# A change to a kernel

A Trainium2 kernel in raw Bass. Each change is traced through the code before it is run; then its result is given, and at the end why.

## The inputs

From the reference program:

~~~python
kernel_name = 'mk_gnn_ffn_d2_gnn_r16_11a3be'
~~~

The reference program's inputs, by name, type and shape:

~~~text
x: float32 [3125, 256]
src: int32 [53125]
dst: int32 [53125]
L0_gnn_Wq: float32 [256, 256]
L0_gnn_bq: float32 [256]
L0_gnn_Wk: float32 [256, 256]
L0_gnn_bk: float32 [256]
L0_gnn_Wv: float32 [256, 256]
L0_gnn_bv: float32 [256]
L0_gnn_Wp: float32 [256, 256]
L0_gnn_bp: float32 [256]
L0_gnn_ln_g: float32 [256]
L0_gnn_ln_b: float32 [256]
L0_gnn_W1: float32 [1024, 256]
L0_gnn_b1: float32 [1024]
L0_gnn_W2: float32 [256, 1024]
L0_gnn_b2: float32 [256]
L0_ffn_Wg: float32 [256, 8]
L0_ffn_bg: float32 [8]
L0_ffn_W1: float32 [8, 256, 1024]
L0_ffn_b1: float32 [8, 1024]
L0_ffn_W2: float32 [8, 1024, 256]
L0_ffn_b2: float32 [8, 256]
L1_gnn_W1: float32 [256, 512]
L1_gnn_a_src1: float32 [4, 128]
L1_gnn_a_dst1: float32 [4, 128]
L1_gnn_b1: float32 [512]
L1_gnn_W2: float32 [512, 512]
L1_gnn_a_src2: float32 [4, 128]
L1_gnn_a_dst2: float32 [4, 128]
L1_gnn_b2: float32 [512]
L1_gnn_W3: float32 [512, 256]
L1_gnn_a_src3: float32 [1, 256]
L1_gnn_a_dst3: float32 [1, 256]
L1_gnn_b3: float32 [256]
L1_gnn_M1: float32 [256, 256]
L1_gnn_mb1: float32 [256]
L1_gnn_M2: float32 [256, 128]
L1_gnn_mb2: float32 [128]
L1_gnn_M3: float32 [128, 256]
L1_gnn_mb3: float32 [256]
L1_ffn_Wr: float32 [256, 8]
L1_ffn_br: float32 [8]
L1_ffn_ln_g: float32 [8, 256]
L1_ffn_ln_b: float32 [8, 256]
L1_ffn_W1: float32 [8, 256, 1024]
L1_ffn_b1: float32 [8, 1024]
L1_ffn_W2: float32 [8, 1024, 256]
L1_ffn_b2: float32 [8, 256]
~~~

## The kernel

This version passes the check below. Parts that the changes do not touch are left out, as marked.

~~~python
from contextlib import ExitStack
import numpy as np
import concourse.bass as bass
from concourse import mybir
F32, BF16, I32, U32 = mybir.dt.float32, mybir.dt.bfloat16, mybir.dt.int32, mybir.dt.uint32
ALU = mybir.AluOpType
ACT = mybir.ActivationFunctionType
AX = mybir.AxisListType
P = 128
N, C, EDGES = 3125, 256, 53125
TILES = -(-N // P)
LAST = N - (TILES - 1) * P
PAIRS = -(-EDGES // (2 * P))
ITEMS = PAIRS + TILES - 1
SUBS = 2 * ITEMS
SUBP = -(-SUBS // P) * P
BLK = SUBP // P
GB = PAIRS // 2
# ... lines 19 to 22 left out
EXPERTS = 8
GROUP = 2 * P
SLOTS_X = (2 * N + EXPERTS * (GROUP - 1)) // GROUP
# ... lines 26 to 31 stand in the diff
        self.eng, self.sem, self.base, self.local, self.per, self.start, self.turns = eng, sem, 0, 0, None, 0, 0
    def loop(self, turns, per):
        self.start, self.per, self.turns = self.base + self.local, per, turns
# ... lines 35 to 50 left out
def apart(ph, eng):
    eng.sem_inc(ph.passes, 1)
def ready(t, slots=2):
    return t + slots + 1
def free(t):
    return t + 1
# ... lines 57 to 62 left out
def staggered(eng, n, steps, order=None, unrolled=False):
# ... lines 64 to 82 left out
def ringed(eng, n, ring, steps):
# ... lines 84 to 96 left out
    for r in range(ring):
        turn(n - ring, n // ring - 1, r, ring)
class Kit:
# ... lines 100 to 106 stand in the diff
        self.iota_row = sb("iota_row", [P, 256], F32)
        self.iota_p = sb("iota_p", [P, 1], F32)
        self.x = sb("x", [P, TILES, C], F32)
        self.h = sb("h", [P, TILES, TABW], F32)
        self.acc = sb("acc", [P, TILES, ACCW], F32)
        self.item_tile = sb("item_tile", [1, ITEMS + 8], I32)
        self.src_of = sb("src_of", [P, SUBP], I32)
        self.dst_in = sb("dst_in", [P, SUBP], F32)
        self.src_hi = sb("src_hi", [P, SUBP], F32)
        self.is_last = sb("is_last", [P, SUBP], F32)
        self.dst_rows = dram("dst_rows", [SUBP, P], BF16)
        self.src_rows = dram("src_rows", [SUBP, P], BF16)
# ... lines 119 to 126 stand in the diff
        return self.ctx.enter_context(self.nc.sbuf_tensor(name, shape, dt))
    def dram(self, name, shape, dt):
        return self.nc.dram_tensor(name, shape, dt, kind="Internal").ap()
class Phase:
    def __init__(self, k, name):
        self.k, self.name, self.ctx, self.sems = k, name, ExitStack(), []
        self.passes = self.sem("passes")
# ... lines 134 to 139 left out
    def sem(self, name):
        self.sems.append(self.k.nc.alloc_semaphore(name=f"{self.name}_{name}"))
        return self.sems[-1]
    def sb(self, name, shape, dt=F32):
        return self.ctx.enter_context(self.k.nc.sbuf_tensor(f"{self.name}_{name}", shape, dt))
    def block(self):
        return self.ctx.enter_context(self.k.nc.Block())
# ... lines 147 to 151 left out
        cleared, base, link = ph.sem("cleared"), ph.sem("base"), ph.sem("link")
        loaded = [ph.sem(f"loaded{g}") for g in range(TILES // 5)]
        m = Moments(k, ph, k.x, 1e-5, rstd, shift)
        block = ph.block()
        @block.gpsimd
        def _(pool):
            nc.gpsimd.memset(k.x[:, TILES - 1, :], 0.0).then_inc(cleared, 1)
            nc.gpsimd.iota(k.iota_row[:], pattern=[[1, 256]], base=0, channel_multiplier=0,
                           allow_small_or_imprecise_dtypes=True).then_inc(base, 1)
            nc.gpsimd.iota(k.iota_p[:], pattern=[[0, 1]], base=0, channel_multiplier=1,
                           allow_small_or_imprecise_dtypes=True).then_inc(base, 1)
# ... lines 163 to 175 left out
        def _(act):
            m.roots(act)
        @block.sync
        def _(sp):
            for g in range(TILES // 5):
                n = 5 if g < TILES // 5 - 1 else 4
                sp.dma_start(k.x[:, 5 * g:5 * g + n, :],
                             k.ins["x"][5 * g * P:(5 * g + n) * P, :].rearrange("(t p) c -> p t c", p=P)).then_inc(loaded[g], 16)
            sp.wait_ge(cleared, 1)
            sp.dma_start(k.x[0:LAST, TILES - 1, :], k.ins["x"][(TILES - 1) * P:N, :]).then_inc(loaded[-1], 16)
            sp.wait_ge(loaded[-1], 32)
def phase_items(k):
    nc = k.nc
    tail = EDGES - (PAIRS - 1) * 2 * P
# ... lines 190 to 209 left out
        block = ph.block()
        kb = [(0, P), (P, ITEMS - P)]
        @block.gpsimd
        def _(pool):
            nc.gpsimd.memset(dst_i[:], NOWHERE).then_inc(filled, 1)
            nc.gpsimd.memset(src_i[:], 0).then_inc(filled, 1)
            nc.gpsimd.iota(iota_k[:], pattern=[[1, ITEMS]], base=0, channel_multiplier=0,
                           allow_small_or_imprecise_dtypes=True).then_inc(iotas, 1)
            nc.gpsimd.iota(lim[:], pattern=[[P, TILES - 1]], base=P, channel_multiplier=0,
                           allow_small_or_imprecise_dtypes=True).then_inc(iotas, 1)
# ... lines 220 to 316 left out
    def __init__(self, k, ph, src, eps, rstd, shift):
        self.k, self.src, self.eps, self.rstd, self.shift = k, src, eps, rstd, shift
        self.stats, self.mv, self.both = ph.sb("stats", [P, 5, 6]), ph.sb("mv", [P, 5, 2]), ph.sb("both", [P, TILES, 2])
        self.var_ready, self.root_ready = ph.sem("var_ready"), ph.sem("root_ready")
# ... lines 321 to 335 left out
def phase_norm(k, name, src, eps, rstd, shift):
    nc = k.nc
    group = 5
    with Phase(k, name) as ph:
        m = Moments(k, ph, src, eps, rstd, shift)
        link = ph.sem("link")
        block = ph.block()
        @block.vector
        def _(dve):
# ... lines 345 to 347 left out
            with dve.Fori(0, turns) as g:
# ... lines 349 to 357 left out
                c.full()
            c.over()
            m.finish(dve, v, c)
# ... lines 361 to 367 stand in the diff
        staged_tile = ph.sb("staged_tile", [P, 2, kb * P])
        turned_tile = ph.sb("turned_tile", [P, 2, kb * P])
        loaded = ph.sem("loaded")
# ... lines 371 to 376 stand in the diff
        block = ph.block()
# ... lines 378 to 385 stand in the diff
                    sp.wait_ge(act_taken, ready(last))
                sp.dma_start(dst, src).then_inc(stored, 16)
            if loads:
                sp.wait_ge(loaded, 16 * len(loads))
            if stores:
                sp.wait_ge(stored, 16 * len(stores))
        @block.vector
        def _(dve):
# ... lines 394 to 399 left out
            def stage_step(t, slot):
                dve.wait_ge(turned, free(t))
                cs.at(t)
                stage(ph, t, slot, staged_tile[:, slot, :], cs).then_inc(staged, 1)
                cs.full()
            def evac_step(t, slot):
                dve.wait_ge(made, ready(t))
                ce.at(t)
                evac(ph, t, slot, pso[slot], ce).then_inc(taken, 1)
                ce.full()
# ... lines 410 to 418 stand in the diff
            def copy_step(t, slot):
                act.wait_ge(turned, ready(t))
                act.wait_ge(made, free(t))
                nc.scalar.copy(turned_tile[:, slot, :], pst[slot][:, 0:kb * P]).then_inc(copied, 1)
            def exp_step(t, slot):
                act.wait_ge(ph.capped, t + 1)
                act.activation(ph.buf[exps][:, slot, :], ph.buf[exps][:, slot, :], ACT.Exp).then_inc(ph.exped, 1)
            def evac_step(t, slot):
                act.wait_ge(made, ready(t))
# ... lines 428 to 463 left out
def row(buf, t, a, b):
    return buf[:, bass.ds(t, 1), a:b].rearrange("p a c -> p (a c)")
def tile_stores(table, src, width):
    out = []
    for g in range(0, TILES, 5):
        out.append((g + 4, table[g * P:(g + 5) * P, 0:width].rearrange("(t p) c -> p t c", p=P), src[:, g:g + 5, 0:width]))
    return out
# ... lines 471 to 478 left out
        sb=[("wq", [P, 2, C], F32), ("wkv", [P, 2, 2 * C], F32), ("bq", [P, C], F32), ("bkv", [P, 2 * C], F32)],
        loads=[("wq", weights(a["L0_gnn_Wq"])), ("wkv", weights(a["L0_gnn_Wkv"])),
               ("bq", wide(a["L0_gnn_bq"])), ("bkv", wide(a["L0_gnn_bkv"]))],
        stores=tile_stores(k.kv_table, k.acc, 2 * C))
def load_batches(sp, used, credits, tables, row_in, between=lambda: None):
    def load(b, slot):
        for table, tile in tables:
# ... lines 486 to 490 left out
        for slot in range(2):
            sp.wait_ge(used, i * 8 + (4 * slot + 4 + credits))
            load(2 * i + (2 + slot), slot)
def phase_attention_edges(k):
    nc = k.nc
    RING = 8
    S = 4
# ... lines 498 to 504 stand in the diff
        hot = ph.sb("hot", [P, S, 2 * P])
# ... lines 506 to 512 stand in the diff
            ph.sem(s) for s in ("hot_t_made", "q_made", "multiplied", "reduced", "clipped", "exped", "hot_made",
                                "weighted", "summed", "added"))
        link_a, link_h = ph.sem("link_a"), ph.sem("link_h")
        psq, pso = k.ps[0:S], k.ps[S:2 * S]
        block = ph.block()
        @block.sync
        def _(sp):
# ... lines 520 to 539 stand in the diff
            act.sem_inc(exped, S)
            act.sem_inc(hot_made, S)
            def one_hot_t(t, r, i):
                act.wait_ge(row_in[r // 4], (i + 1) * 16)
                act.wait_ge(q_made, free(t))
# ... lines 545 to 569 left out
        def _(pe):
# ... lines 571 to 580 left out
            def sums(t, r, i):
# ... lines 582 to 588 left out
                mm.then_inc(summed, 1)
            ringed(pe, ITEMS, RING, [q_of_edges, None, None, None, None, sums])
        @block.vector
        def _(dve):
            v = nc.vector
            v.memset(one_col[:], 1.0).then_inc(consts, 1)
# ... lines 595 to 602 stand in the diff
                dve.wait_ge(reduced, t + S - 1)
                v.tensor_tensor(prod[:, r % 2, :], psq[r % S][:, 0:2 * C], rows[:, r, :, 0:C], ALU.mult).then_inc(multiplied, 1)
            def reduce(t, r, i):
                dve.wait_ge(multiplied, ready(t, S))
                dve.wait_ge(exped, free(t))
# ... lines 608 to 612 left out
            def weigh(t, r, i):
                dve.wait_ge(summed, free(t))
                dve.wait_ge(exped, ready(t, S))
                e = out_rows[:, r % S, :, C:W].rearrange("p s (h o) -> p s h o", o=1).to_broadcast([P, 2, HEADS0, HD0])
                v.tensor_tensor(out_rows[:, r % S, :, 0:C].rearrange("p s (h d) -> p s h d", d=HD0),
                                rows[:, r, :, C:2 * C].rearrange("p s (h d) -> p s h d", d=HD0), e, ALU.mult
                                ).then_inc(weighted, 1)
# ... lines 620 to 633 stand in the diff
def phase_attention_out(k, rstd, shift):
    nc, a = k.nc, k.ins
    def stage(ph, t, slot, dst, c):
# ... lines 637 to 655 left out
        self.rows, self.turned = ph.sb("rows", [P, 2, 2, C]), ph.sb("turned", [P, 2, 2, GROUP])
# ... lines 657 to 663 left out
def ffn_tensor(k, f, pe, n, wait_rows, wait_up, wait_down, multi, first, tail=GROUP):
# ... lines 665 to 702 left out
    staggered(pe, n, [turn, up, down], unrolled=not multi)
def turned_copy(k, f, dve, n, of, tail=GROUP):
# ... lines 705 to 710 left out
        ps = k.ps[slot]
# ... lines 712 to 720 left out
def ffn_scalar(k, f, act, n, expert, tail=GROUP, unrolled=False):
# ... lines 722 to 740 left out
    groups, tail = -(-TILES // 2), P if TILES % 2 else GROUP
# ... lines 742 to 747 left out
        block = ph.block()
        loads = [(b1_rows[:], a["L0_gnn_b1"].rearrange("(j q) -> j q", q=P)),
                 (f.w1[:, 0], a["L0_gnn_W1"].rearrange("(p b) n -> p b n", b=2)),
                 (f.w2[:, 0], a["L0_gnn_W2"].rearrange("(j q) n -> q j n", q=P)),
                 (b2[:], wide(a["L0_gnn_b2"])),
                 (ln_g[:], a["L0_gnn_ln_g"].rearrange("(p b) -> p b", b=2)),
                 (ln_b[:], a["L0_gnn_ln_b"].rearrange("(p b) -> p b", b=2))]
        @block.sync
        def _(sp):
            for dst, src in loads:
                sp.dma_start(dst, src).then_inc(f.weights_in, 16)
            sp.wait_ge(f.weights_in, 16 * len(loads))
        @block.tensor
        def _(pe):
            def turn_biases():
                pe.wait_ge(f.weights_in, 16 * len(loads))
                nc.tensor.transpose(k.ps[7][:, 0:HID // P], b1_rows[:], k.ident[0:HID // P, 0:HID // P]).then_inc(f.biases_turned, 1)
                pe.wait_ge(f.biases_turned, 2)
            ffn_tensor(k, f, pe, groups, lambda e, t, s: e.wait_ge(f.rows_ready, ready(t)),
                       lambda e, t, s: None, lambda e, t, s: None, False, turn_biases, tail)
        @block.scalar
        def _(act):
            act.wait_ge(f.biases_turned, 1)
            act.copy(f.b1[:, 0, :], k.ps[7][:, 0:HID // P]).then_inc(f.biases_turned, 1)
            act.wait_ge(f.biases_turned, 2)
            ffn_scalar(k, f, act, groups, lambda t: lambda j: f.b1[:, 0, j:j + 1], tail, True)
# ... lines 774 to 801 left out
    def __init__(self, k, ctx, name):
        def sb(n, shape, dt):
            return ctx.enter_context(k.nc.sbuf_tensor(f"{name}_{n}", shape, dt))
        self.logits = sb("logits", [P, TILES, EXPERTS], F32)
        self.share = sb("share", [P, TILES, 2], F32)
        self.slot_in = sb("slot_in", [P, HALVES], I32)
        self.slot_out = sb("slot_out", [P, HALVES], I32)
        self.expert = sb("expert", [P, 64], I32)
# ... lines 810 to 821 left out
def phase_route(k, name, r):
    nc = k.nc
    TE = TILES * EXPERTS
    CHUNK = 10
    with Phase(k, name) as ph:
        hot = ph.sb("hot", [P, 2, TILES, EXPERTS])
# ... lines 828 to 830 left out
        both, incl, pos, tmp = (ph.sb(n, [P, TILES, EXPERTS]) for n in ("both", "incl", "pos", "tmp"))
# ... lines 832 to 842 left out
        node, pick, empty = (ph.sb(n, [P, HALVES]) for n in ("node", "pick", "empty"))
        tile_i, tile_f = ph.sb("tile_i", [P, HALVES], I32), ph.sb("tile_f", [P, HALVES])
        of_tile = ph.sb("of_tile", [P, 2, 64])
        link, diff, exped, masked, counted, named, found = (ph.sem(s) for s in ("link", "diff", "exped", "masked", "counted", "named", "found"))
        zeroed = ph.sem("zeroed")
        block = ph.block()
        @block.scalar
        def _(act):
            act.wait_ge(diff, 1)
            act.activation(e2[:], r1[:], ACT.Exp).then_inc(exped, 1)
# ... lines 853 to 955 left out
        scale, offset = ph.sb("scale", [P, EXPERTS, 2]), ph.sb("offset", [P, EXPERTS, 2])
        drained = [ph.sem(f"drained{s}") for s in range(2)]
        shared_in = ph.sem("shared_in")
        block = ph.block()
        shared = 3 if norm else 1
# ... lines 961 to 985 left out
        def _(pe):
            def turn_biases():
                pe.wait_ge(f.weights_in, 16)
                nc.tensor.transpose(k.ps[7][:, 0:EXPERTS * HID // P], b1_rows[:],
                                    k.ident[0:EXPERTS * HID // P, 0:EXPERTS * HID // P]).then_inc(f.biases_turned, 1)
                pe.wait_ge(f.biases_turned, 2)
            ffn_tensor(k, f, pe, SLOTS_X, rows_there, up_there, down_there, True, turn_biases)
# ... lines 993 to 1018 left out
            def gather(t, slot):
                if t >= 2:
                    pool.wait_ge(f.turns, free(t))
                for s in range(2):
                    nc.gpsimd.indirect_dma_start(f.rows[:, slot, s, :], None, k.normed,
                                                 bass.IndirectOffsetOnAxis(ap=r.slot_in[:, 2 * t + s:2 * t + s + 1], axis=0)
                                                 ).then_inc(f.rows_in[slot], 16)
# ... lines 1026 to 1040 left out
        added, link, stored = ph.sem("added"), ph.sem("link"), ph.sem("stored")
        m = None if last else Moments(k, ph, k.x, 1e-5, rstd, shift)
        block = ph.block()
# ... lines 1044 to 1078 left out
        def _(act):
            if m:
                m.roots(act)
# ... lines 1082 to 1090 left out
        def sb(n, shape):
            return ctx.enter_context(k.nc.sbuf_tensor(f"span_{n}", shape, BF16))
# ... lines 1093 to 1095 left out
        self.tail = sb("tail", [P, BLK, P])
# ... lines 1097 to 1100 left out
def phase_spans(k, s, layers):
# ... lines 1102 to 1108 left out
    for w, vecs, wa in layers:
        parts.append((w, vecs, wa, take(w.shape[0] // P, w.shape[1]), take(2, w.shape[1])))
    prod = take(1, 512)
    with Phase(k, "spans") as ph:
        key, off = ph.sb("key", [P, BLK, P]), ph.sb("off", [P, BLK, P])
        first_next = ph.sb("first_next", [P, BLK])
        first, last_ = ph.sb("first", [4, SUBP + 1]), ph.sb("last", [4, SUBP + 1])
# ... lines 1116 to 1118 left out
        block = ph.block()
# ... lines 1120 to 1179 left out
        def _(pe):
            pe.wait_ge(flagged, 1)
            for b in range(BLK):
# ... lines 1183 to 1196 stand in the diff
    @staticmethod
    def buffers(k, ctx, heads):
# ... lines 1199 to 1220 stand in the diff
    HT = H * TILES
    with Phase(k, f"gat{g.n}_scores") as ph:
        rows = ph.sb("rows", [P, 2, 2, 4 * 256], BF16)
        hot = ph.sb("hot", [P, 4, 2, 256], BF16)
# ... lines 1225 to 1232 left out
        block = ph.block()
        bank, dst_bank = k.ps[0:4], k.ps[4:8]
        @block.sync
        def _(sp):
            load_batches(sp, hots, 4, [(k.src_rows, rows[:, 0]), (k.dst_rows, rows[:, 1])], row_in)
# ... lines 1238 to 1271 left out
        def _(act):
            act.sem_inc(dst_taken, 4)
            def take(t, r, i):
                act.wait_ge(made, ready(t, 4))
                act.copy(g.of_dst[:, :, bass.ds(2 * t, 2)],
                         dst_bank[r % 4][:, 0:4 * H].rearrange("p (s h) -> p h s", s=2)).then_inc(dst_taken, 1)
            ringed(act, ITEMS, RING, [take])
        @block.vector
        def _(dve):
# ... lines 1281 to 1301 left out
            def mask(t, r, i):
                dve.wait_ge(hots, ready(t, 4))
                dve.wait_ge(made, ready(t, 4))
                dve.wait_ge(picks, free(t))
# ... lines 1306 to 1308 left out
            def pick(t, r, i):
                dve.wait_ge(masked, ready(t, 4))
# ... lines 1311 to 1327 stand in the diff
                for b in range(BLK):
                    mm = nc.tensor.transpose(k.ps[h][:, b * P:(b + 1) * P], g.of_src[:, h, b * P:(b + 1) * P], k.ident[:])
                mm.then_inc(turned, 1)
            for way, (data, col) in enumerate(((run, P - 1), (back, 0))):
# ... lines 1332 to 1334 left out
                mm.then_inc(ends_in, 1)
                pe.wait_ge(carried, way + 1)
                for b in range(BLK):
                    mm = nc.tensor.transpose(k.ps[5][:, b * H:(b + 1) * H], into[0:H, b * P:(b + 1) * P], k.ident[0:H, 0:H])
                mm.then_inc(cins, 1)
            pe.wait_ge(passed, 1)
            for h in range(H):
# ... lines 1342 to 1357 stand in the diff
                dve.wait_ge(turned, h + 1)
                c(v.tensor_tensor(flat(back[:, h]), k.ps[h][:, 0:SUBP], flat(s.in_item[:]), ALU.add))
# ... lines 1360 to 1386 left out
            for h in range(H):
                for b in range(BLK):
                    c.mark(v.scalar_tensor_tensor(back[:, h, b, :], s.tail[:, b, :], cin[:, b, h:h + 1], back[:, h, b, :],
# ... lines 1390 to 1396 stand in the diff
                c(v.tensor_tensor(g.last_max[:, :, h], top[:, h, 0:SUBS], k.is_last[:, 0:SUBS], ALU.mult))
            c(v.tensor_copy(g.last_max[:, :, H], k.is_last[:, 0:SUBS]))
            c(v.tensor_tensor(top, top, al_d, ALU.add))
            c(v.scalar_tensor_tensor(top, top, 0.2, top, ALU.mult, ALU.max))
            c(v.tensor_tensor(z, g.of_src[:], al_d, ALU.add))
# ... lines 1402 to 1502 stand in the diff
        alone = ph.sb("alone", [P, 1, TILES])
        top, e = (ph.sb(n, [P, 4, TILES])[:, 0:H, :] for n in ("top", "e"))
        link, shifted, exped = ph.sem("link"), ph.sem("shifted"), ph.sem("exped")
        block = ph.block()
        @block.scalar
        def _(act):
            act.wait_ge(shifted, 1)
            act.activation(g.own[:], e, ACT.Exp).then_inc(exped, 1)
        @block.vector
        def _(dve):
# ... lines 1513 to 1521 stand in the diff
            c(v.tensor_tensor(e, al_s, al_d, ALU.add))
            c(v.scalar_tensor_tensor(e, e, 0.2, e, ALU.mult, ALU.max))
# ... lines 1524 to 1538 stand in the diff
        for h in range(H):
            last = v.scalar_tensor_tensor(dst[:, h * D:(h + 1) * D], part[:, slot, h * D:(h + 1) * D], g.inv[:, h, bass.ds(t, 1)],
                                          ph.buf["bias"][:, h * D:(h + 1) * D], ALU.mult, ALU.add)
        return last
    return stage
def elu_attended(k, g):
# ... lines 1545 to 1552 stand in the diff
    def divide(ph, t, slot):
        part = ph.buf["part"][:, slot, :]
        ph.dve.wait_ge(ph.summed, t + 1)
        for h in range(H):
            cols = slice(h * D, (h + 1) * D)
            last = v.scalar_tensor_tensor(part[:, cols], part[:, cols], g.inv[:, h, bass.ds(t, 1)],
                                          ph.buf["bias"][:, cols], ALU.mult, ALU.add)
        last.then_inc(ph.divided, 1)
# ... lines 1561 to 1568 left out
def phase_mlp(k, g):
    nc, a = k.nc, k.ins
    HIDDEN2 = a["L1_gnn_M2"].shape[1]
    def relu_to_h(width):
        def evac(ph, t, slot, ps, c):
            tmp = ph.buf["tmp"]
            c(nc.vector.tensor_tensor(tmp[:, slot, :], ps[0][:, 0:width], ph.buf["mb"][:], ALU.add))
            return nc.vector.tensor_scalar(row(k.h, t, 0, width), tmp[:, slot, :], 0.0, None, ALU.max)
        return evac
    def stage_h(width):
        def stage(ph, t, slot, dst, c):
            return nc.vector.tensor_copy(dst, row(k.h, t, 0, width))
        return stage
    def add_to_x(ph, t, slot, ps, c):
        tmp = ph.buf["tmp"]
        c(nc.vector.tensor_tensor(tmp[:, slot, :], ps[0][:, 0:C], ph.buf["mb"][:], ALU.add))
# ... lines 1585 to 1591 stand in the diff
                loads=[("w", weights(a["L1_gnn_M2"])), ("mb", wide(a["L1_gnn_mb2"]))])
    phase_dense(k, "mlp3", 1, [("w", C)], stage_h(HIDDEN2), 0, add_to_x, 1, sb=bufs(1, C),
                loads=[("w", weights(a["L1_gnn_M3"])), ("mb", wide(a["L1_gnn_mb3"]))])
def attention_layers(k, rstd, shift):
    a = k.ins
    heads, width = a["L1_gnn_a_src1"].shape
    with ExitStack() as ctx:
        s = Spans(k, ctx)
        buf = Gat.buffers(k, ctx, heads)
        layers = []
        for n in (1, 2, 3):
            w, vecs = a[f"L1_gnn_W{n}"], (a[f"L1_gnn_a_src{n}"], a[f"L1_gnn_a_dst{n}"])
# ... lines 1604 to 1616 stand in the diff
            loads = [("bias", wide(a[f"L1_gnn_b{n}"]))]
        phase_mlp(k, g)
# ... lines 1619 to 1659 left out
~~~

## The check

Each version is built for the chip and then run in the instruction-level simulator with its race detector on. The run must end, and the outputs must be finite and agree with the reference within bounds. A version can fail by a data race, a semaphore race, a deadlock, NaN or inf, wrong values, a read of memory that it has not written, or a refusal by the build. The simulator fills memory that was never written with NaN and refuses most reads of bytes that still belong to an earlier tile.

## Change 1, to the kernel above

~~~diff
--- before.py
+++ after.py
@@ -26,6 +26,7 @@
 PICKS = 2 * TILES
 HALVES = SLOTS_X * GROUP // P
 TABW = 516
+ROOM = TILES * TABW
 ACCW = 524
 class Chain:
     def __init__(self, eng, sem):
@@ -100,7 +101,8 @@
     def __init__(self, nc, ctx, ins, out):
         self.nc, self.ctx, self.ins, self.out = nc, ctx, ins, out
         sb, dram = self.sb, self.dram
-        self.ps = [ctx.enter_context(nc.psum_tensor(f"ps{i}", [P, 512], F32)) for i in range(8)]
+        self.psum = ctx.enter_context(nc.psum_tensor("ps", [P, 8, 512], F32))
+        self.ps = [self.psum[:, i, :] for i in range(8)]
         self.ident = sb("ident", [P, P], F32)
         self.ones = sb("ones", [P, P], F32)
         self.before = sb("before", [P, P], F32)
@@ -119,8 +121,8 @@
         self.key_rows = dram("key_rows", [SUBP + 1, P], F32)
         self.off_rows = dram("off_rows", [SUBP, P], F32)
         self.kv_table = dram("kv_table", [TILES * P, 512], F32)
-        self.h_table = dram("h_table", [TILES * P, TABW], F32)
-        self.h_table3 = dram("h_table3", [TILES * P, 257], F32)
+        self.h_table = dram("h_table", [TILES * P, 512], F32)
+        self.h_table3 = dram("h_table3", [TILES * P, C], F32)
         self.normed = dram("normed", [TILES * P, C], F32)
         self.picked_out = dram("picked_out", [PICKS * P + SLOTS_X * GROUP, C], F32)
     def sb(self, name, shape, dt):
@@ -361,7 +363,7 @@
         @block.scalar
         def _(act):
             m.roots(act)
-def phase_dense(k, name, kb, outs, stage, per_stage, evac, per_evac, loads=(), sb=(), stores=(), exps=None, evac_act=None, ahead=None):
+def phase_dense(k, name, kb, outs, stage, per_stage, evac, per_evac, loads=(), sb=(), stores=(), exps=None, evac_act=None, ahead=None, fetch=None):
     nc = k.nc
     with Phase(k, name) as ph:
         ph.buf = {n: ph.sb(n, shape, dt) for n, shape, dt in sb}
@@ -371,6 +373,7 @@
         staged, turned, copied, made, taken, act_taken = (
             ph.sem(s) for s in ("staged", "turned", "copied", "made", "taken", "act_taken"))
         link_s, link_e, stored = ph.sem("link_s"), ph.sem("link_e"), ph.sem("stored")
+        ph.fetched = [ph.sem(f"fetched{g}") for g in range(TILES // 5)]
         ph.capped, ph.exped, ph.summed, ph.divided = (ph.sem(s) for s in ("capped", "exped", "summed", "divided"))
         pst = [k.ps[0], k.ps[1]]
         pso = [[k.ps[2 + s * len(outs) + j] for j in range(len(outs))] for s in range(2)]
@@ -378,8 +381,16 @@
         nload = 0
         @block.sync
         def _(sp):
+            def fetch_rows(g):
+                sp.dma_start(k.h[:, 5 * g:5 * g + 5, 0:fetch.W],
+                             fetch.table[5 * g * P:5 * (g + 1) * P, :].rearrange("(t p) c -> p t c", p=P)).then_inc(ph.fetched[g], 16)
+            if fetch:
+                fetch_rows(0)
             for dst, src in loads:
                 sp.dma_start(ph.buf[dst][:] if isinstance(dst, str) else dst, src).then_inc(loaded, 16)
+            if fetch:
+                for g in range(1, TILES // 5):
+                    fetch_rows(g)
             for last, dst, src in stores:
                 sp.wait_ge(taken, ready(last))
                 if evac_act:
@@ -410,9 +421,9 @@
             ph.dve = dve
             if ahead:
                 first, second = (lambda t, slot, f=f: f(ph, t, slot) for f in ahead)
-                staggered(dve, TILES, [first, second, stage_step, None, evac_step], [2, 4, 1, 0])
+                staggered(dve, TILES, [first, second, stage_step, None, evac_step], [2, 4, 1, 0], unrolled=bool(fetch))
             else:
-                staggered(dve, TILES, [stage_step, None, evac_step])
+                staggered(dve, TILES, [stage_step, None, evac_step], unrolled=bool(fetch))
         @block.scalar
         def _(act):
             act.sem_inc(copied, 2)
@@ -498,7 +509,6 @@
     W = C + HEADS0
     with Phase(k, "edges0") as ph:
         rows = ph.sb("rows", [P, RING, 2, 2 * C])
-        index = ph.sb("index", [P, RING, 2], I32)
         dst_row = ph.sb("dst_row", [P, 2, 4 * 256], BF16)
         minus_p, one_col, warm = ph.sb("minus_p", [P, 1]), ph.sb("one_col", [P, 1]), ph.sb("warm", [P, 1])
         hot_t = ph.sb("hot_t", [P, S, 256])
@@ -506,7 +516,7 @@
         prod = ph.sb("prod", [P, 2, 2 * C])
         score = ph.sb("score", [P, S, 2 * HEADS0])
         out_rows = ph.sb("out_rows", [P, S, 2, W])
-        cleared, consts, indexed = ph.sem("cleared"), ph.sem("consts"), ph.sem("indexed")
+        cleared, consts = ph.sem("cleared"), ph.sem("consts")
         gathered = [ph.sem(f"gathered{r}") for r in range(RING)]
         row_in = [ph.sem(f"row_in{s}") for s in range(2)]
         hot_t_made, q_made, multiplied, reduced, clipped, exped, hot_made, weighted, summed, added = (
@@ -520,20 +530,16 @@
             load_batches(sp, hot_t_made, S, [(k.dst_rows, dst_row)], row_in)
         @block.gpsimd
         def _(pool):
-            def gather(t, r, i):
-                pool.wait_ge(indexed, t + 1)
-                apart(ph, pool)
+            for t in range(ITEMS):
+                r = t % RING
+                if t >= RING:
+                    pool.wait_ge(weighted, S + t - RING + 1)
                 for s in range(2):
                     nc.gpsimd.indirect_dma_start(rows[:, r, s, :], None, k.kv_table,
-                                                 bass.IndirectOffsetOnAxis(ap=index[:, r, s:s + 1], axis=0)
+                                                 bass.IndirectOffsetOnAxis(ap=k.src_of[:, 2 * t + s:2 * t + s + 1], axis=0)
                                                  ).then_inc(gathered[r], 16)
-                if isinstance(t, int) and t == 1:
+                if t == 1:
                     nc.gpsimd.memset(k.acc[:, :, 0:W], 0.0).then_inc(cleared, 1)
-            for r in range(RING):
-                gather(r, r, 0)
-            with pool.Fori(1, ITEMS // RING) as i:
-                for r in range(RING):
-                    gather(i * RING + r, r, i)
         @block.scalar
         def _(act):
             act.sem_inc(hot_t_made, S)
@@ -595,8 +601,6 @@
             v.tensor_scalar(minus_p[:], k.iota_p[:], -1.0, None, ALU.mult).then_inc(consts, 1)
             for s in (multiplied, reduced, clipped, weighted, added):
                 dve.sem_inc(s, S)
-            def stage_index(t, r):
-                v.tensor_copy(index[:, r, :], k.src_of[:, bass.ds(2 * t, 2)]).then_inc(indexed, 1)
             def multiply(t, r, i):
                 dve.wait_ge(gathered[r], (i + 1) * 32)
                 dve.wait_ge(q_made, ready(t, S))
@@ -620,14 +624,11 @@
             def add(t, r, i):
                 n = dve.value_load(k.item_tile[0:1, bass.ds(t, 1)], min_val=0, max_val=TILES - 1)
                 dve.wait_ge(weighted, ready(t, S))
-                stage_index(t + RING, r)
                 dve.wait_ge(summed, ready(t, S))
                 dve.wait_ge(cleared, 1)
                 dve.wait_ge(added, t + S)
                 v.tensor_tensor(row(k.acc, n, 0, W), row(k.acc, n, 0, W), pso[r % S][:, 0:W], ALU.add
                                 ).then_inc(added, 1)
-            for r in range(RING):
-                stage_index(r, r)
             ringed(dve, ITEMS, RING, [multiply, reduce, clip, weigh, add])
 def item_rows(table, t, n):
     return table[bass.ds(2 * t, 2 * n), :].rearrange("s e -> (s e)").rearrange("(a c) -> a c", a=1).to_broadcast([P, n * 256])
@@ -1183,14 +1184,16 @@
                 mm = nc.tensor.transpose(k.ps[0][:, b * P:(b + 1) * P], same[:, b, :], k.ident[:])
             mm.then_inc(turned, 1)
 class Gat:
-    def __init__(self, buf, n, heads, width, table):
+    def __init__(self, k, buf, n, heads, width, table):
         self.n, self.H, self.D, self.table = n, heads, width, table
-        self.W = heads * (width + 1)
+        self.W = heads * width
         self.of_node = buf["of_node"][:, 0:2 * heads, :]
         self.of_src = buf["of_src"][:, 0:heads, :]
         self.of_dst = buf["shared"][:, 0:2 * heads * SUBP].rearrange("p (h e) -> p h e", e=SUBP)
-        ring = 8 if heads == 1 else 4
-        self.rows = buf["shared"][:, 0:ring * 2 * self.W].rearrange("p (r s w) -> p r s w", s=2, w=self.W)
+        self.tail = 2 * heads + 1
+        self.sums = buf["shared"][:, 0:SUBS * self.tail].rearrange("p (s w) -> p s w", w=self.tail)
+        self.ring = ROOM // (2 * self.W)
+        self.rows = k.h[:].rearrange("p t w -> p (t w)")[:, 0:self.ring * 2 * self.W].rearrange("p (r s w) -> p r s w", s=2, w=self.W)
         self.last_max = buf["last_max"][:, :, 0:heads + 1]
         self.own = buf["own"][:, 0:heads, :]
         self.inv = buf["inv"][:, 0:heads, :]
@@ -1199,22 +1202,18 @@
         shapes = {"of_node": [P, 2 * heads, TILES], "of_src": [P, heads, SUBP], "shared": [P, max(2 * heads * SUBP, 8 * ACCW)],
                   "last_max": [P, SUBS, heads + 1], "own": [P, heads, TILES], "inv": [P, heads, TILES]}
         return {n: ctx.enter_context(k.nc.sbuf_tensor(f"gat_{n}", s, F32)) for n, s in shapes.items()}
-def phase_gat_dense(k, g, kb, w, wa, ahead, stage, sb, loads):
+def phase_gat_dense(k, g, kb, w, wa, ahead, stage, sb, loads, fetch):
     nc = k.nc
     H, D = g.H, g.D
-    def node(t):
-        return k.h[:, bass.ds(t, 1), 0:g.W].rearrange("p a (h d) -> p (a h) d", d=D + 1)
     def evac(ph, t, slot, ps, c):
         v = nc.vector
-        apart(ph, c.eng)
-        v.tensor_copy(node(t)[:, :, D], k.ones[:, 0:H])
         return v.tensor_copy(g.of_node[:, :, bass.ds(t, 1)].rearrange("p h a -> p (h a)"), ps[1][:, 0:2 * H])
     def evac_act(t, ps):
-        return nc.scalar.copy(node(t)[:, :, 0:D], ps[0][:, 0:H * D].rearrange("p (h d) -> p h d", d=D))
+        return nc.scalar.copy(row(k.h, t, 0, g.W), ps[0][:, 0:g.W])
     phase_dense(k, f"gat{g.n}", kb, [("w", H * D), (wa, 2 * H)], stage, 0, evac, 0,
                 sb=sb + [("w", [P, kb, H * D], F32)], loads=loads + [("w", weights(w))],
                 exps="neg" if ahead else None, evac_act=evac_act, ahead=ahead,
-                stores=tile_stores(g.table, k.h, g.W))
+                stores=tile_stores(g.table, k.h, g.W), fetch=fetch)
 def phase_gat_scores(k, g):
     nc, H = k.nc, g.H
     RING = 8
@@ -1311,17 +1310,34 @@
                 v.tensor_reduce(g.of_src[:, :, bass.ds(2 * t, 2)].rearrange("p h s -> p s h"), picked[:, r % 2], AX.X, ALU.add
                                 ).then_inc(picks, 1)
             ringed(dve, ITEMS, RING, [one_hots, None, mask, pick])
-def phase_gat_softmax(k, g, s):
-    nc, H = k.nc, g.H
-    with Phase(k, f"gat{g.n}_softmax") as ph:
-        run, back = ph.sb("run", [P, H, BLK, P]), ph.sb("back", [P, H, BLK, P])
+def phase_gat_edges(k, g, s):
+    nc, H, D, W = k.nc, g.H, g.D, g.W
+    RING, BATCH, BANKS_, TAILS, LAG = g.ring, 4, 7, 14, 5
+    FULL = W + g.tail
+    by_act = H // 2
+    by_dve = H - by_act
+    with Phase(k, f"gat{g.n}_edges") as ph:
+        work = ph.sb("work", [P, 2, H, BLK, P])
+        run, back = work[:, 0], work[:, 1]
         ends, into = ph.sb("ends", [4, SUBP]), ph.sb("into", [4, SUBP])
         cin = ph.sb("cin", [P, BLK, H])
         turned, masked, scanned, ends_in, carried, cins, passed, back_out, taken, shifted, exped, link = (
             ph.sem(n) for n in ("turned", "masked", "scanned", "ends_in", "carried", "cins", "passed", "back_out", "taken",
                                 "shifted", "exped", "link"))
-        z = back[:].rearrange("p h b e -> p h (b e)")
+        z = back.rearrange("p h b e -> p h (b e)")
+        hot = work[:].rearrange("p a h b e -> p (a h b e)")[:, 0:6 * BATCH * P] if H > 1 else ph.sb("hot", [P, 6 * BATCH * P])[:]
+        hot = hot.rearrange("p (g i e) -> p g i e", g=3, i=2 * BATCH)
+        nought = ph.sb("nought", [P, 1])
+        gathered = [ph.sem(f"gathered{r}") for r in range(RING)]
+        marked, weighed, scaled, summed, added, tailed, cleared, noughts = (
+            ph.sem(n) for n in ("marked", "weighed", "scaled", "summed", "added", "tailed", "cleared", "noughts"))
         block = ph.block()
+        def heads(t, h0, h1):
+            return g.rows[:, t % RING, :, h0 * D:h1 * D].rearrange("p s (h d) -> p s h d", d=D)
+        def rows_sum(t):
+            return k.ps[t % BANKS_][:, 0:W]
+        def tail_sum(t):
+            return k.ps[BANKS_][:, t % TAILS * 16:t % TAILS * 16 + g.tail]
         @block.tensor
         def _(pe):
             for h in range(H):
@@ -1342,16 +1358,51 @@
                 for b in range(BLK):
                     mm = nc.tensor.transpose(k.ps[h][:, b * P:(b + 1) * P], back[:, h, b, :], k.ident[:])
                 mm.then_inc(back_out, 1)
+            pe.wait_ge(tailed, 1)
+            for t in range(ITEMS):
+                if t % BATCH == 0:
+                    pe.wait_ge(marked, t // BATCH + 1)
+                pe.wait_ge(weighed, t + 1)
+                if by_act:
+                    pe.wait_ge(scaled, t + 1)
+                if t >= BANKS_:
+                    pe.wait_ge(added, t - BANKS_ + 1)
+                for e in range(2):
+                    one_hot = hot[:, t // BATCH % 3, t % BATCH * 2 + e, :]
+                    nc.tensor.matmul(rows_sum(t), one_hot, g.rows[:, t % RING, e, :], start=(e == 0), stop=(e == 1))
+                    mm = nc.tensor.matmul(tail_sum(t), one_hot, g.sums[:, 2 * t + e, :], start=(e == 0), stop=(e == 1))
+                mm.then_inc(summed, 1)
         @block.gpsimd
         def _(pool):
-            nc.gpsimd.memset(k.acc[:, :, 0:g.W + H + 1], 0.0)
+            for t in range(ITEMS):
+                r = t % RING
+                if t >= RING:
+                    pool.wait_ge(summed, t - RING + 1)
+                for e in range(2):
+                    nc.gpsimd.indirect_dma_start(g.rows[:, r, e, :], None, g.table,
+                                                 bass.IndirectOffsetOnAxis(ap=k.src_of[:, 2 * t + e:2 * t + e + 1], axis=0)
+                                                 ).then_inc(gathered[r], 16)
         @block.scalar
         def _(act):
+            act.wait_ge(noughts, 1)
+            act.copy(k.acc[:, :, 0:FULL], nought[:].rearrange("p (t a) -> p t a", t=1).to_broadcast([P, TILES, FULL])
+                     ).then_inc(cleared, 1)
             act.wait_ge(shifted, 1)
-            act.activation(g.of_src[:], z, ACT.Exp).then_inc(exped, 1)
+            act.activation(g.sums[:, :, 0:H], z[:, :, 0:SUBS].rearrange("p h s -> p s h"), ACT.Exp).then_inc(exped, 1)
+            act.copy(g.sums[:, :, H:g.tail], g.last_max[:]).then_inc(tailed, 1)
+            act.wait_ge(exped, 1)
+            if by_act:
+                for t in range(ITEMS):
+                    act.wait_ge(gathered[t % RING], (t // RING + 1) * 32)
+                    for e in range(2):
+                        for h in range(by_dve, H):
+                            cols = g.rows[:, t % RING, e, h * D:(h + 1) * D]
+                            last = act.mul(cols, cols, g.sums[:, 2 * t + e, h:h + 1])
+                    last.then_inc(scaled, 1)
         @block.vector
         def _(dve):
             v, c = nc.vector, Chain(dve, link)
+            v.memset(nought[:], 0.0).then_inc(noughts, 1)
             def flat(a):
                 return a.rearrange("p b e -> p (b e)")
             for h in range(H):
@@ -1390,7 +1441,7 @@
                                                   ALU.add, ALU.max))
             c.wait()
             dve.sem_inc(passed, 1)
-            top, al_s, al_d = run[:].rearrange("p h b e -> p h (b e)"), g.of_dst[:, 0:H, :], g.of_dst[:, H:2 * H, :]
+            top, al_s, al_d = run.rearrange("p h b e -> p h (b e)"), g.of_dst[:, 0:H, :], g.of_dst[:, H:2 * H, :]
             for h in range(H):
                 dve.wait_ge(back_out, h + 1)
                 c(v.tensor_tensor(top[:, h, :], k.ps[h][:, 0:SUBP], al_s[:, h, :], ALU.max))
@@ -1402,101 +1453,32 @@
             c(v.scalar_tensor_tensor(z, z, 0.2, z, ALU.mult, ALU.max))
             c(v.tensor_tensor(z, z, top, ALU.subtract))
             v.tensor_scalar(z, z, 0.0, None, ALU.min).then_inc(shifted, 1)
-def phase_gat_edges(k, g):
-    nc, H, D = k.nc, g.H, g.D
-    S = 4
-    RING = 2 * S if H == 1 else S
-    by_act = H * 3 // 4
-    lo_heads = max(1, H // 2)
-    A = lo_heads * (D + 1)
-    B = g.W - A + H + 1
-    with Phase(k, f"gat{g.n}_edges") as ph:
-        rows = [g.rows[:, r] for r in range(RING)]
-        index = ph.sb("index", [P, RING, 2], I32)
-        hot = ph.sb("hot", [P, S, 2, H + 1, P])
-        indexed = ph.sem("indexed")
-        gathered = [ph.sem(f"gathered{r}") for r in range(RING)]
-        bare, weighed, scaled, summed, added = (ph.sem(n) for n in ("bare", "weighed", "scaled", "summed", "added"))
-        psa, psb = k.ps[0:S], k.ps[S:2 * S]
-        block = ph.block()
-        @block.gpsimd
-        def _(pool):
-            with pool.Fori(0, ITEMS // RING) as i:
-                for r in range(RING):
-                    pool.wait_ge(indexed, i * RING + r + 1)
-                    apart(ph, pool)
-                    for s in range(2):
-                        nc.gpsimd.indirect_dma_start(rows[r][:, s, :], None, g.table,
-                                                     bass.IndirectOffsetOnAxis(ap=index[:, r, s:s + 1], axis=0)
-                                                     ).then_inc(gathered[r], 16)
-        @block.scalar
-        def _(act):
-            act.sem_inc(scaled, S)
-            def scale(t, r, i):
-                slot = r % S
-                act.wait_ge(bare, ready(t, S))
-                act.wait_ge(summed, free(t))
-                for s in range(2):
-                    for h in range(H - by_act, H):
-                        last = act.mul(hot[:, slot, s, h, :], hot[:, slot, s, H, :],
-                                       g.of_src[:, h, bass.ds(2 * t + s, 1)])
-                last.then_inc(scaled, 1)
-            if by_act:
-                ringed(act, ITEMS, RING, [scale])
-        @block.tensor
-        def _(pe):
-            pe.sem_inc(summed, S)
-            def sums(t, r, i):
-                slot = r % S
-                pe.wait_ge(gathered[r], (i + 1) * 32)
-                pe.wait_ge(weighed, ready(t, S))
-                if by_act:
-                    pe.wait_ge(scaled, ready(t, S))
-                pe.wait_ge(added, free(t))
-                for h in range(H):
-                    out = psa[slot][:, h * (D + 1):(h + 1) * (D + 1)] if h < lo_heads else \
-                        psb[slot][:, (h - lo_heads) * (D + 1):(h - lo_heads + 1) * (D + 1)]
-                    for s in range(2):
-                        nc.tensor.matmul(out, hot[:, slot, s, h, :], rows[r][:, s, h * (D + 1):(h + 1) * (D + 1)],
-                                         start=(s == 0), stop=(s == 1))
-                for s in range(2):
-                    mm = nc.tensor.matmul(psb[slot][:, B - H - 1:B], hot[:, slot, s, H, :],
-                                          g.last_max[:, bass.ds(2 * t + s, 1), :].rearrange("p a h -> p (a h)"),
-                                          start=(s == 0), stop=(s == 1))
-                mm.then_inc(summed, 1)
-            ringed(pe, ITEMS, RING, [sums])
-        @block.vector
-        def _(dve):
-            v = nc.vector
-            for n in (bare, weighed, added):
-                dve.sem_inc(n, S)
-            def stage_index(t, r):
-                v.tensor_copy(index[:, r, :], k.src_of[:, bass.ds(2 * t, 2)]).then_inc(indexed, 1)
-            def one_hots(t, r, i):
-                slot = r % S
-                dve.wait_ge(summed, free(t))
-                dve.wait_ge(scaled, free(t)) if by_act else None
-                for s in range(2):
-                    last = v.tensor_scalar(hot[:, slot, s, H, :], k.iota_row[:, 0:P], k.dst_in[:, bass.ds(2 * t + s, 1)],
-                                           None, ALU.is_equal)
-                last.then_inc(bare, 1)
-                for s in range(2):
-                    for h in range(H - by_act):
-                        last = v.tensor_scalar(hot[:, slot, s, h, :], k.iota_row[:, 0:P], k.dst_in[:, bass.ds(2 * t + s, 1)],
-                                               g.of_src[:, h, bass.ds(2 * t + s, 1)], ALU.is_equal, ALU.mult)
-                last.then_inc(weighed, 1)
-            def add(t, r, i):
-                slot = r % S
-                n = dve.value_load(k.item_tile[0:1, bass.ds(t, 1)], min_val=0, max_val=TILES - 1)
-                dve.wait_ge(summed, ready(t, S))
-                stage_index(t + RING, r)
-                dve.wait_ge(added, t + S)
-                v.tensor_tensor(row(k.acc, n, 0, A), row(k.acc, n, 0, A), psa[slot][:, 0:A], ALU.add)
-                v.tensor_tensor(row(k.acc, n, A, A + B), row(k.acc, n, A, A + B), psb[slot][:, 0:B], ALU.add
-                                ).then_inc(added, 1)
-            for r in range(RING):
-                stage_index(r, r)
-            ringed(dve, ITEMS, RING, [one_hots, None, add])
+            dve.wait_ge(exped, 1)
+            dve.wait_ge(cleared, 1)
+            def weigh(t):
+                if t % BATCH == 0:
+                    if t >= 3 * BATCH:
+                        dve.wait_ge(summed, t - 2 * BATCH)
+                    v.tensor_tensor(hot[:, t // BATCH % 3],
+                                    k.iota_row[:, 0:P].rearrange("p (a n) -> p a n", a=1).to_broadcast([P, 2 * BATCH, P]),
+                                    k.dst_in[:, 2 * t:2 * (t + BATCH)].rearrange("p (s a) -> p s a", a=1).to_broadcast([P, 2 * BATCH, P]),
+                                    ALU.is_equal).then_inc(marked, 1)
+                dve.wait_ge(gathered[t % RING], (t // RING + 1) * 32)
+                alpha = g.sums[:, 2 * t:2 * t + 2, 0:by_dve].rearrange("p s (h o) -> p s h o", o=1)
+                v.tensor_tensor(heads(t, 0, by_dve), heads(t, 0, by_dve), alpha.to_broadcast([P, 2, by_dve, D]), ALU.mult
+                                ).then_inc(weighed, 1)
+            def add(t):
+                n = dve.value_load(k.item_tile[0:1, t:t + 1], min_val=0, max_val=TILES - 1)
+                dve.wait_ge(summed, t + 1)
+                if t:
+                    dve.wait_ge(added, t)
+                v.tensor_tensor(row(k.acc, n, 0, W), row(k.acc, n, 0, W), rows_sum(t), ALU.add)
+                v.tensor_tensor(row(k.acc, n, W, FULL), row(k.acc, n, W, FULL), tail_sum(t), ALU.add).then_inc(added, 1)
+            for t in range(ITEMS + LAG):
+                if t < ITEMS:
+                    weigh(t)
+                if t >= LAG:
+                    add(t - LAG)
 def phase_gat_nodes(k, g):
     nc, H, D = k.nc, g.H, g.D
     with Phase(k, f"gat{g.n}_nodes") as ph:
@@ -1513,9 +1495,9 @@
             v, c = nc.vector, Chain(dve, link)
             acc = k.acc[:].rearrange("p t w -> p w t")
             al_s, al_d = g.of_node[:, 0:H, :], g.of_node[:, H:2 * H, :]
-            c(v.tensor_scalar(alone[:], acc[:, g.W + H:g.W + H + 1, :], -1.0, 1.0, ALU.mult, ALU.add))
+            c(v.tensor_scalar(alone[:], acc[:, g.W + 2 * H:g.W + 2 * H + 1, :], -1.0, 1.0, ALU.mult, ALU.add))
             c(v.tensor_tensor(top, al_s, alone[:].to_broadcast([P, H, TILES]), ALU.mult))
-            c(v.tensor_tensor(top, top, acc[:, g.W:g.W + H, :], ALU.add))
+            c(v.tensor_tensor(top, top, acc[:, g.W + H:g.W + 2 * H, :], ALU.add))
             c(v.tensor_tensor(top, top, al_s, ALU.max))
             c(v.tensor_tensor(top, top, al_d, ALU.add))
             c(v.scalar_tensor_tensor(top, top, 0.2, top, ALU.mult, ALU.max))
@@ -1524,15 +1506,16 @@
             c(v.tensor_tensor(e, e, top, ALU.subtract))
             v.tensor_scalar(e, e, 0.0, None, ALU.min).then_inc(shifted, 1)
             dve.wait_ge(exped, 1)
-            c(v.tensor_tensor(top, g.own[:], acc[:, D:g.W:D + 1, :], ALU.add))
+            c(v.tensor_tensor(top, g.own[:], acc[:, g.W:g.W + H, :], ALU.add))
             c(v.tensor_scalar(top, top, 1e-16, None, ALU.add))
             v.reciprocal(g.inv[:], top)
 def stage_attended(k, g):
     nc, H, D = k.nc, g.H, g.D
     def stage(ph, t, slot, dst, c):
         v, part = nc.vector, ph.buf["part"]
+        ph.dve.wait_ge(ph.fetched[t // 5], 16)
         for h in range(H):
-            a, b = h * (D + 1), h * (D + 1) + D
+            a, b = h * D, (h + 1) * D
             c.mark(v.scalar_tensor_tensor(part[:, slot, h * D:(h + 1) * D], row(k.h, t, a, b), g.own[:, h, bass.ds(t, 1)],
                                           row(k.acc, t, a, b), ALU.mult, ALU.add))
         c.wait()
@@ -1545,8 +1528,9 @@
     nc, H, D = k.nc, g.H, g.D
     v = nc.vector
     def add_own(ph, t, slot):
+        ph.dve.wait_ge(ph.fetched[t // 5], 16)
         for h in range(H):
-            a, b = h * (D + 1), h * (D + 1) + D
+            a, b = h * D, (h + 1) * D
             last = v.scalar_tensor_tensor(ph.buf["part"][:, slot, h * D:(h + 1) * D], row(k.h, t, a, b), g.own[:, h, bass.ds(t, 1)],
                                           row(k.acc, t, a, b), ALU.mult, ALU.add)
         last.then_inc(ph.summed, 1)
@@ -1585,7 +1569,7 @@
         return nc.vector.tensor_tensor(row(k.x, t, 0, C), row(k.x, t, 0, C), tmp[:, slot, :], ALU.add)
     def bufs(kb, width):
         return [("w", [P, kb, width], F32), ("mb", [P, width], F32), ("tmp", [P, 2, width], F32)]
-    phase_dense(k, "mlp1", 2, [("w", 2 * P)], stage_attended(k, g), g.H, relu_to_h(2 * P), 1,
+    phase_dense(k, "mlp1", 2, [("w", 2 * P)], stage_attended(k, g), g.H, relu_to_h(2 * P), 1, fetch=g,
                 sb=bufs(2, 2 * P) + [("part", [P, 2, C], F32), ("bias", [P, C], F32)],
                 loads=[("w", weights(a["L1_gnn_M1"])), ("mb", wide(a["L1_gnn_mb1"])), ("bias", wide(a["L1_gnn_b3"]))])
     phase_dense(k, "mlp2", 2, [("w", HIDDEN2)], stage_h(2 * P), 0, relu_to_h(HIDDEN2), 1, sb=bufs(2, HIDDEN2),
@@ -1604,13 +1588,13 @@
             shape = [P, w.shape[0] // P, 2 * vecs[0].shape[0]]
             layers.append((w, vecs, ctx.enter_context(k.nc.sbuf_tensor(f"gat{n}_wa", shape, F32))))
         phase_spans(k, s, layers)
+        g = None
         ahead, stage, sb, loads, kb = None, stage_normed(k, k.x, rstd, shift), [], [], C // P
         for n, H, D, table in ((1, heads, width, k.h_table), (2, heads, width, k.h_table), (3, 1, C, k.h_table3)):
-            g = Gat(buf, n, H, D, table)
-            phase_gat_dense(k, g, kb, layers[n - 1][0], layers[n - 1][2], ahead, stage, sb, loads)
+            before, g = g, Gat(k, buf, n, H, D, table)
+            phase_gat_dense(k, g, kb, layers[n - 1][0], layers[n - 1][2], ahead, stage, sb, loads, before)
             phase_gat_scores(k, g)
-            phase_gat_softmax(k, g, s)
-            phase_gat_edges(k, g)
+            phase_gat_edges(k, g, s)
             phase_gat_nodes(k, g)
             (ahead, stage), kb = elu_attended(k, g), H * D // P
             sb = [("part", [P, 2, H * D], F32), ("neg", [P, 2, H * D], F32), ("bias", [P, H * D], F32)]
~~~

### Trace

**Step 1. The hunks.**
- `ROOM` = 25·516 = 12900.
- PSUM becomes one tensor `[P, 8, 512]`; `k.ps[i]` is bank i.
- `h_table` gets width 512, `h_table3` width 256.
- `phase_dense` gains `fetch`, semaphores `fetched0..4`, `fetch_rows` into `k.h`, and an unrolled DVE loop.
- `edges0` loses `index`, `indexed` and `stage_index`; the gathers are unrolled, read `k.src_of` and wait on `weighted`.
- `Gat`: `W = heads*width`, `tail`, `sums` in `shared`, `rows` in `k.h`.
- `phase_gat_dense` drops the ones column.
- Softmax and edges merge: `work`, `hot`, `nought`, `rows_sum` in banks 0 to 6, `tail_sum` in bank 7, new PE, Pool, ACT and DVE loops.
- The nodes phase and the stages take new `acc` columns, and the stages wait on `fetched`.
- The driver passes the previous layer as `fetch`.

**Step 2. Constants.** TILES = 25, PAIRS = 208, ITEMS = 232, SUBS = 464, SUBP = 512, BLK = 4. The head count comes from an input shape. The passing code bounds it: `top` has 4 rows and `TABW` = 516 = 4·129, which gives H = 4, D = 128. Then W = 512, tail = 9, FULL = 521 ≤ 524 and ring = 12900 // 1024 = 12. Layer 3 has W = 256, tail = 3 and ring = 25.

**Step 3. Bounds.** `sums` needs 464·9 = 4176 elements, and `shared` has max(4096, 4192) = 4192. `hot` needs 6·4·128 = 3072 of the 4096 in `work`. The last batch, t = 228, reads `dst_in[:, 456:464]`, inside 512. The last `tail_sum` slot spans columns 208 to 216. All fit.

**Step 4. The `edges0` gathers.** Can gather t overwrite slot r while it is still read? `weighted` starts at S = 4, and weigh(u) brings it to 4 + u + 1. At t = 8 the line `pool.wait_ge(weighted, S + t - RING + 1)` asks for 5, so weigh(0) is complete; at t = 231 it asks for 228, which is weigh(223). multiply(u) also reads the slot. weigh waits on `exped`, downstream of reduce, which waits `multiplied`; the clip and exp lines are left out. The removed waits were on `indexed` only. `src_of` comes from an earlier phase.

**Step 5. `sums` over `of_dst`.** Both lie in `shared`. The last DVE read of `al_d` is `c(v.tensor_tensor(z, g.of_src[:], al_d, ALU.add))`, chained ahead of the increment of `shifted`. ACT writes `g.sums` after `act.wait_ge(shifted, 1)`. The exp writes columns 0:H and the copy columns H:tail, so they are disjoint. PE waits only `tailed`, yet each item also waits `weighed`, and DVE raises that after `dve.wait_ge(exped, 1)`. The body of `Chain` is left out.

**Step 6. `hot` over `work`.** For H = 4, `hot` covers `run` (elements 0 to 2047) and half of `back`. ACT's exp reads `z`, which is `back`. The first weigh follows `dve.wait_ge(exped, 1)`, and `exped` follows `shifted`, which follows the chained reads of `top`. For reuse, at t = 12 `dve.wait_ge(summed, t - 2 * BATCH)` asks for 4: items 0 to 3, the readers of group 0, are done. `summed` sits on the last matmul, and the Trainium skill ("PSUM — Partial Sum Buffer") states that matmuls start and complete in program order. Closed.

**Step 7. The row ring in `k.h`.** The dense phase stored `k.h` and waited `stored` before ending. Gather 12 waits `summed` ≥ 1, and item 0's matmuls followed `weighed` and `scaled`. DVE scales heads 0 and 1, ACT heads 2 and 3, both after `gathered` ≥ 32·(t // RING + 1), each slot with its own semaphore. `act.wait_ge(exped, 1)` orders ACT's own scale reads. Semaphores number 1 + 12 + 25 + 8 = 46 in layer 3, under the 256 on the core, of which some are reserved.

**Step 8. Deadlock.** DVE runs weigh(t), then add(t − 5). PE item 7 needs `added` ≥ 1; add(0) follows weigh(5) and needs only `summed` ≥ 1. weigh(12) needs gather 12, hence `summed` ≥ 1, and `summed` ≥ 4, all earlier items. No cycle forms.

**Step 9. Banks 0 to 6.** Item t writes bank t % 7 after `pe.wait_ge(added, t - BANKS_ + 1)`, so add(t − 7) is over; the Trainium skill gives VectorE a strict FIFO queue, with `added` on the second instruction of the pair. For items 0 to 6, the softmax reads of these banks precede `shifted`, then `tailed`, which PE awaits. The first add of each pair writes `acc` columns 0:W and is ordered against the next pair by `dve.wait_ge(added, t)`.

**Step 10. Bank 7, written-bits.** Item t does `start` on its tail slot and accumulates at e = 1. Between these, only matmuls to another bank run, so no second `start` clears bank 7 in mid-group. A later item's `start` clears bits and leaves data, so unread slots keep their sums.

**Step 11. Bank 7, two engines.** `tail_sum(t)` is always `k.ps[BANKS_]`, bank 7; only the columns move, at 16·(t % 14). Does anything keep PE's write apart from DVE's read of this bank?
- add(0) reads columns 0 to 8 after `dve.wait_ge(summed, t + 1)`, that is `summed` ≥ 1.
- PE item 5 writes columns 80 to 88 after `weighed` ≥ 6, `scaled` ≥ 6 and `marked` ≥ 2. weigh(5) is the DVE step just before add(0). Since 5 < 7, no wait on `added` applies.
- Item 6 is likewise not waited against add(1).
- In the middle, item 100 waits `added` ≥ 94, while add(95) follows weigh(100) directly and reads slot 95 % 14 = 11 as PE writes slot 100 % 14 = 2.
- At the end, item 231 waits `added` ≥ 225 while add(226) runs.

All 128 partitions take part on both sides, so every quadrant is shared. The Trainium skill ("PSUM — Partial Sum Buffer") states that two engines on one bank and quadrant collide even at disjoint columns, and that PSUM must be guarded by bank, not by address. The bytes are disjoint, since slot reuse at distance 14 is covered by the `added` wait, but no semaphore separates the engines on the bank. The removed code kept each item's tail in `psb[slot]`, a bank of its own, guarded by `pe.wait_ge(added, free(t))`. This is an unordered bank conflict, already in layer 1.

**Step 12. Remaining places.** `fetch_rows(g)` reloads five tiles of the previous table, and the stages wait `fetched[t // 5]` ≥ 16; unrolling makes t an integer for that index. The evacuation into row t of `k.h` follows `made`, downstream of the stage that read the row. Stores to `h_table` in layer 2 wait `taken`, after that group's fetch. The `acc` columns match `sums`: denominators at W:W+H, maxima at W+H:W+2H, flag at W+2H. ACT zeroes `acc` after `noughts`, and DVE waits `cleared`. Pool touches no PSUM, and each add takes one PSUM input. The SBUF total cannot be formed from the printed lines.

**Step 13. Forecast.** Values, bounds and waits close everywhere except bank 7. There PE's tail matmuls for item t and DVE's read in add(t − 5) are unordered on the same bank for nearly every item, first in `gat1_edges`. A refusal for space or for the broadcast operands would come earlier but has no support in the printed lines. The version is expected to fail by a PSUM bank conflict; it would pass only if the check went by bytes alone.

Verdict before the run: it fails with a data race (chance of passing: 30 in 100).

### Result

The version failed with a data race.

~~~text
PsumBankConflict: PSUM bank conflict (core 0): DVE READ(ps) and the earlier PE WRITE(ps) both use PSUM bank 7, partitions 0-31, and nothing orders them: the earlier instruction is PE instruction #5963 and engine DVE is only synchronized with PE instructions through #5953.
Prior Instruction I-8655 :  PE Matmult out=[dt.float32@ps_set+3632:[[4096, 128], [1, 9]]] in=[dt.float32@gat_shared_set+54:[[4192, 128], [1, 9]], dt.float32@gat1_edges_work_set+768:[[4096, 128], [1, 128]]] start_tensor_calc=True stop_tensor_calc=False tile_size=(128, 128) tile_position=(0, 0) 
Current Instruction I-13238 : DVE TensorTensor out=[dt.float32@acc_set:R[DVE_tmp_13243][[13100, 128], [1, 9]]] in=[dt.float32@acc_set:R[DVE_tmp_13243][[13100, 128], [1, 9]], dt.float32@ps_set+3584:[[4096, 128], [1, 9]]] op=AluOpType.add  update:S[gat1_edges_added]++1
~~~

## Trying a fix

Step 11 found it. The PE write at 3632, tail slot 3, is item 3 (`sums` offset 54); the DVE read at 3584 is add(0). #5953 ends item 0, ten matmuls before #5963. Each tail needs a bank covered by the `added` wait.

~~~diff
--- before.py
+++ after.py
@@ -1313,5 +1313,5 @@
 def phase_gat_edges(k, g, s):
     nc, H, D, W = k.nc, g.H, g.D, g.W
-    RING, BATCH, BANKS_, TAILS, LAG = g.ring, 4, 7, 14, 5
+    RING, BATCH, BANKS_, LAG = g.ring, 4, 4, 5
     FULL = W + g.tail
     by_act = H // 2
@@ -1338,5 +1338,5 @@
             return k.ps[t % BANKS_][:, 0:W]
         def tail_sum(t):
-            return k.ps[BANKS_][:, t % TAILS * 16:t % TAILS * 16 + g.tail]
+            return k.ps[BANKS_ + t % BANKS_][:, 0:g.tail]
         @block.tensor
         def _(pe):
~~~

Rows use banks 0 to 3 and tails 4 to 7. Item t + 4 waits `added` >= t + 1, so add(t) has read both banks; add(t) waits `summed` >= t + 1. Fewer banks could deadlock, but PE item t - 2 needs only add(t - 6), done before weigh(t), and weigh(t) needs at most item t - 9. The main risk is a hidden fault in the later `fetch` phases, whose `staggered` and `Chain` bodies are left out. Chance of passing: 77 in 100.

The patched version passed the check.

The run confirms that separate tail banks remove the conflict, in all three layers; the patched version was not run on a chip. It is a cure: DVE's read and PE's next write to any sum bank are ordered by `added`. The row rotation falls from seven banks to four, so PE item t waits for add(t − 4), which DVE issues after weigh(t + 1). The merged phase and the unrolled gathers stay. The feared fault in the `fetch` phases did not show.

## Why change 1 failed

The deciding rule is in the Trainium skill ("PSUM — Partial Sum Buffer"): two engines must be kept apart per bank and quadrant, even at disjoint columns. Before the change, each item's tail lay in `psb[slot]`, and `pe.wait_ge(added, free(t))` held PE back until the last reader of that bank was done.

By that page the kernel goes wrong on a chip too when the accesses overlap: status 1004, and colliding reads mostly return wrong data (not run).

The trace in hindsight. Step 11 decided it, by the right cause. Its numbers recount: `added` ≥ 94 and ≥ 225, slots 11 and 2, columns 80 to 88. It worked item 5 against add(0); the message names item 3, another item unordered against the same read.

The message settles step 13's doubts: the build refused nothing, and the check goes by bank, not by bytes. Width 9 and the row length 4096 of `work` (1024·H) confirm step 2's inferred H = 4; the row length 4192 is step 3's size of `shared`, which any H up to 4 would give.

Steps 4 and 5 rested on left-out lines (clip, exp, `Chain`), and so did step 12's chain through `made`. The trace named no second fault, and the pass of the patched version showed none.

To carry over. When a change packs several in-flight matmul results into column slots of one PSUM bank, check whether semaphores order each VectorE or ScalarE access to that bank against every PE write to the same bank in the same 32-partition quadrants, not only against writes to the same columns.
